# A change to a kernel

A Trainium2 kernel in raw Bass. Each change is traced through the code before it is run; then its result is given, and at the end why.

## The inputs

From the reference program:

~~~python
kernel_name = 'mk_seq_postln_d1_jaxref_r8_41af75'
~~~

The reference program's inputs, by name, type and shape:

~~~text
L0_attn_hidden_states: float32 [8, 512, 128]
L0_attn_W_in: float32 [512, 128]
L0_attn_conv_w: float32 [256, 4]
L0_attn_conv_b: float32 [256]
L0_attn_log_dt: float32 [256]
L0_attn_log_A_real: float32 [256, 8]
L0_attn_A_imag: float32 [256, 8]
L0_attn_C_re: float32 [256, 8]
L0_attn_C_im: float32 [256, 8]
L0_attn_D: float32 [256]
L0_attn_W_out: float32 [128, 256]
L0_ffn_gate_w: float32 [8, 128]
L0_ffn_gate_b: float32 [8]
L0_ffn_expert_bias: float32 [8]
L0_ffn_w1: float32 [8, 128, 512]
L0_ffn_b1: float32 [8, 512]
L0_ffn_w2: float32 [8, 512, 128]
L0_ffn_b2: float32 [8, 128]
~~~

## The kernel

This version passes the check below. Parts that the changes do not touch are left out, as marked.

~~~python
import math
from contextlib import ExitStack
import numpy as np
import concourse.bass as bass
from concourse import mybir
F32 = mybir.dt.float32
I32 = mybir.dt.int32
U32 = mybir.dt.uint32
ALU = mybir.AluOpType
ACT = mybir.ActivationFunctionType
AX = mybir.AxisListType
P = 128
BATCH, SEQ, DM = 8, 512, 128
CHAN, STATES, TAPS = 256, 8, 4
EXPERTS, DFF = 8, 512
TOKENS = BATCH * SEQ
CHUNK = P
CHUNKS = SEQ // CHUNK
TILES = TOKENS // P
PAIRS = TILES // 2
GH = 8
STRIPS, STRIP = 4, 32
PAIR = GH // STRIPS
GROUPS = CHAN // GH
LAGS = CHUNKS - 1
SCOLS = LAGS * BATCH
KLEN = CHUNK + 1
KROW = 2 * CHUNK
BLOCKS = TILES + EXPERTS - 1
REGION = TOKENS + P
EMPTY_ROW = EXPERTS // 2 * REGION
SLOT_ROWS = EMPTY_ROW + P
FILL_ROWS = 7
FILL_TURNS = SLOT_ROWS // P // FILL_ROWS
FILLS = (5, 5, 5, 4)
KINDS = EXPERTS + 1
MANY = 1000.0
EARLY_QUADS = 5
EARLY_BLOCKS = 12
assert EARLY_BLOCKS <= 4 * EARLY_QUADS - (EXPERTS - 1) and EARLY_BLOCKS % 4 == 0
QUADS = TILES // 4
SHORT_PAUSE, PAUSED_STORES = 128, 24
ROW = DM + 4
TOKEN_COL = DM
NO_TOKEN = 1 << 17
FCH = DFF // P
EPS = 1e-5
MAGIC = float(1.5 * 2 ** 23)
TWO_PI = 6.2831850
QUARTER = float(math.pi / 2)
TURN = float(1.0 / (2.0 * math.pi))
T_SLOTS = 8
LAG_ORDER = (3, 1, 2)
X_BANKS, Z_BANKS = (4, 5, 0, 1), (2, 3, 6, 7)
LEAD = 3
SN = PAIR * STATES
KERNEL_BANK, ROWS_AFTER = 1, 10
WARMING = 3
A_BATCH = 4
XPAD = TAPS - 1
FIRST = 2 * GH
EARLY = 14
UP_BANKS, SLOT_BANKS, DOWN_BANKS = (0, 1, 4, 5), (2, 3), (6, 7)
AHEAD = 2
HT_LEAD, F1_LEAD = 3, 2
ROWS_RING, OUT_RING, STAGE_RING, DEEP = 12, 12, 4, 4
X1_RING = 8
assert EARLY_BLOCKS == ROWS_RING and BLOCKS == 3 * ROWS_RING + 3
def wait_past(engine, semaphore, count):
    if not isinstance(count, int) or count > 0:
        engine.wait_ge(semaphore, count)
def wait_apart(engine, semaphore, count):
    if not isinstance(count, int) or count > 0:
        engine.wait_ge(semaphore, count)
        engine.nop(nofuse=True)
def build(nc, hidden_t, w_in_t, conv_w, conv_b, states, state_rows, d_skip, w_out, gate_w_t,
          gate_b, expert_bias, w1, b1, w2, b2, out):
    kext = nc.dram_tensor("kernel_rows", [CHAN, KROW], F32).ap()
    rows_dram = nc.dram_tensor("decay_and_turns", [2, P * SN], F32).ap()
    toeplitz = bass.AP(kext.tensor, 0, [[1, P], [KROW, CHAN], [1, CHUNK]])
    slots_dram = nc.dram_tensor("dispatched_rows", [SLOT_ROWS, ROW], F32).ap()
    out_rows = out.rearrange("b l d -> (b l) d")
    ctx = ExitStack()
    with ctx:
        def sb(name, shape, dt=F32):
            return ctx.enter_context(nc.sbuf_tensor(name, shape, dt))
        def sem(name):
            return ctx.enter_context(nc.semaphore(name))
        banks = ctx.enter_context(nc.psum_tensor("banks", [P, 8 * 512], F32))
        bank = [banks[:, i * 512:(i + 1) * 512] for i in range(8)]
        def backwards(i, at, count):
            return bass.AP(banks[:, :].tensor, i * 512 + at, [[8 * 512, P], [CHUNK, count], [-1, CHUNK]])
        X = sb("X", [P, CHAN, TILES])
        Z = sb("Z", [P, CHAN, TILES])
        BR = sb("BR", [P, 3 * 4096])
        CR = sb("CR", [P, GROUPS * KLEN])
        TR = sb("TR", [P, T_SLOTS * GH * CHUNK])
        RE = sb("RE", [P, 4096 + 3840])
        RW, EN = RE[:, 0:4096], RE[:, 4096:]
# ... lines 100 to 108 left out
        XT = sb("XT", [P, A_BATCH, XPAD + SEQ])
# ... lines 110 to 112 left out
        BC = Wx[:, :, :].rearrange("p t c -> p (t c)").rearrange("p (k m c) -> p k m c", k=2, m=4)
        V = Win[:, 0:2 * GH * SCOLS].rearrange("p (k h c) -> p k h c", k=2, h=GH)
# ... lines 115 to 132 left out
        LATE = 2048 + 384
        before = Win[:, 2 * GH * SCOLS:]
# ... lines 135 to 140 left out
        XG = EN[:, 2816:3328].rearrange("p (k h t) -> p k h t", k=2, h=GH)
        YT = EN[:, 3328:3840].rearrange("p (k c) -> p k c", k=2)
        GT = RW[:, 0:2048].rearrange("p (s k c) -> p s k c", s=2, k=4)
# ... lines 144 to 146 left out
        pause = RW[:, 2560:2560 + SHORT_PAUSE]
        X1 = TR[:, 0:4 * X1_RING * ROW].rearrange("p (s k c) -> p s k c", s=X1_RING, k=4)
        x1_tokens = TR[:, 0:4 * X1_RING * ROW].rearrange("p (t c) -> p t c", c=ROW)
        ssq = sb("ssq", [P, 2, 4])
        sd = sb("sd", [P, 2, 4])
        rs = sb("rs", [P, 2, 4])
        LG = EN[:, 3712:3744].rearrange("p (k e) -> p k e", k=4)
        first = EN[:, 3744:3776].rearrange("p (k e) -> p k e", k=4)
        top = EN[:, 3776:3784].rearrange("p (i k) -> p i k", i=2)
        def late(at, shape, dt=F32):
            view = CR[:, LATE + 768 + at:LATE + 768 + at + shape]
            return view if dt == F32 else view.bitcast(dt)
        pos = late(216, 4 * X1_RING, U32).rearrange("p (s k) -> p s k", s=X1_RING)
        posf = late(44, 4)
        ebase = EN[:, 2176:2184]
# ... lines 162 to 172 left out
        OH = EN[:, 0:80].rearrange("p (s e k) -> p s e k", s=2, e=EXPERTS)
# ... lines 174 to 183 left out
        XS = rows_home[:, 0:ROWS_RING * ROW].rearrange("p (s c) -> p s c", s=ROWS_RING)
        F = rows_home[:, 2048:2048 + OUT_RING * DM].rearrange("p (s c) -> p s c", s=OUT_RING)
        stage_home = Z[:, :, :].rearrange("p t c -> p (t c)")
        WS = stage_home[:, 0:STAGE_RING * DFF].rearrange("p (s c) -> p s c", s=STAGE_RING)
        HT = stage_home[:, 2048:2048 + DEEP * DFF].rearrange("p (s c) -> p s c", s=DEEP)
# ... lines 189 to 192 left out
        ers = stage_home[:, 4652:4652 + DEEP]
        x_pairs = X[:, :, :].rearrange("p c (h j b) -> p c h j b", h=2, b=BATCH)
        z_groups = Z[:, :, :].rearrange("p c t -> p (c t)").rearrange(
            "p (g h j b c) -> p h j g b c", g=GROUPS, h=2, j=2, b=BATCH)
        s_params = sem("params_loaded")
        s_win = sem("w_in_loaded")
        s_cw = sem("conv_loaded")
        s_late = sem("late_weights_loaded")
        s_xt = [sem(f"batch_loaded{k}") for k in range(A_BATCH)]
        s_pad = sem("padding_zeroed")
        s_wo = sem("output_weights_loaded")
# ... lines 204 to 254 left out
        s_ba = sem("state_turns_absolute")
        s_be = sem("state_decay_ready")
        s_t = [sem(f"toeplitz_loaded{k}") for k in range(T_SLOTS)]
        s_bc = sem("group_tables_ready")
        s_s = sem("states_summed")
        s_v = sem("states_ready")
        s_y = sem("group_done")
        s_yc = sem("mixer_output_copied")
        s_tp = sem("gated_transposed")
        s_gt = sem("gated_t_copied")
        s_o = sem("mixer_projected")
        s_sq = sem("squares_summed")
        s_sqrt = sem("root_table_loaded")
        s_sd = sem("deviation_ready")
        s_rs = sem("scale_ready")
        s_x1 = sem("x1_ready")
        s_lg = sem("logits_ready")
        s_top = sem("maxima_ready")
        s_empty = sem("empty_rows_ready")
        s_fill = sem("slots_emptied")
        s_pause = sem("pause_over")
        s_last = sem("last_empty_rows_ready")
        s_empties = sem("last_empty_rows_stored")
        s_pl = sem("places_step")
        s_oh = sem("one_hot_ready")
        s_upto = sem("one_hot_summed")
        s_cp = sem("counts_ready")
        s_pos = sem("positions_ready")
        s_be2 = sem("block_experts_ready")
        s_first = sem("block_rows_ready")
        s_sc = [sem(f"rows_dispatched{k}") for k in range(X1_RING)]
        s_rconst = sem("dispatch_constants_ready")
        s_cconst = sem("counting_constants_ready")
        s_oc = sem("one_hot_constants_ready")
        s_ew = sem("expert_weights_loaded")
        s_xs = [sem(f"slots_loaded{k}") for k in range(ROWS_RING)]
        s_ep = sem("slots_transposed")
        s_ext = sem("slots_t_copied")
        s_up = sem("hidden_summed")
        s_ws = [sem(f"first_weights_staged{k}") for k in range(STAGE_RING)]
        s_b1 = sem("first_biases_loaded")
        s_ht = sem("hidden_ready")
        s_dn = sem("expert_out_summed")
        s_f1 = sem("residual_added_to_block")
        s_f2 = sem("expert_bias_added")
        s_f3 = sem("expert_stats_ready")
        s_f4 = sem("expert_moments_ready")
        s_f5 = sem("expert_deviations_ready")
        s_f6 = sem("expert_scale_ready")
        s_f7 = sem("normalized_ready")
        s_out = [sem(f"out_stored{k}") for k in range(OUT_RING)]
        LOG_DT, LOG_A, A_IM, C_RE, C_IM = range(5)
        (DT, EA, AR, AI, TURNS, TH, EM1, ER, CM1, WR, WI, T1, T2, PP, QQ, AXX, AYY, MX, RAT, PHI, AMP, DEN, T3,
         T4) = range(24)
        def block_of(step, behind):
            n = step - behind
            return n if 0 <= n < BLOCKS else None
        def table_values(engine, which, n, last):
            return nc.values_load_multi_w_load_instructions(
                which[0:1, n:n + 4] if isinstance(n, int) else which[0:1, bass.ds(n, 4)], engines=[engine.engine], min_val=0, max_val=last,
                skip_runtime_bounds_check_because="the table is counted on the chip and clamped to its range")[1]
        def projected(slot, k):
            at = (k % 2) * (DM + EXPERTS)
            return bank[2 + slot * 2 + k // 2][:, at:at + DM + EXPERTS]
        def all_projected(slot, first_col, cols):
            pair = banks[:, (2 + slot * 2) * 512:(4 + slot * 2) * 512].rearrange("p (b c) -> p b c", b=2)
            return pair[:, :, 0:2 * (DM + EXPERTS)].rearrange("p b (k c) -> p b k c", k=2)[:, :, :, first_col:first_col + cols]
        def quad_of(step, behind):
            n = step - behind
            if not 0 <= n < QUADS:
                return None
            return n, n % 2, (n + A_BATCH) % BATCH
        def stage_weights(queue, n, e):
            wait_past(queue, s_up, n - (STAGE_RING - 1))
            queue.dma_start(WS[:, n % STAGE_RING, :], w1.rearrange("e d f -> (e d) f")[bass.ds(e * P, P), :])\
                 .then_inc(s_ws[n % STAGE_RING], 16)
        def load_batch(queue, b):
            slot = b % A_BATCH
            queue.dma_start(XT[:, slot, XPAD:], hidden_t[:, b, :]).then_inc(s_xt[slot], 16)
        block = ctx.enter_context(nc.Block(no_gpsimd_drain=True))
        @block.sync
        def _(sp):
# ... lines 337 to 339 left out
            sp.dma_start(cbias[:, :], conv_b.to_broadcast([P, CHAN])).then_inc(s_cb, 16)
            for b in range(2, A_BATCH):
                load_batch(sp, b)
            sp.dma_start(dskip[:, :], d_skip).then_inc(s_late, 16)
# ... lines 344 to 353 left out
            filled = 0
            for b in range(A_BATCH, BATCH):
                turns = FILLS[b - A_BATCH]
                sp.wait_ge(s_a, (b - A_BATCH) * 2 + 2)
                load_batch(sp, b)
                sp.dma_start(rows_of[:, filled:filled + turns, :],
# ... lines 360 to 365 left out
            def load_toeplitz(r, k):
                group = r * T_SLOTS + k
                if not isinstance(r, int):
                    sp.wait_ge(s_tm, group - (T_SLOTS - 1))
                sp.dma_start(Tring[:, k, :, :], toeplitz[:, bass.ds(group * GH, GH), :]).then_inc(s_t[k], 16)
            for k in range(T_SLOTS):
                load_toeplitz(0, k)
            sp.wait_ge(s_xb, PAIRS)
            sp.dma_start(w_out_d, w_out).then_inc(s_wo, 16)
            with sp.Fori(1, GROUPS // T_SLOTS) as r:
                for k in range(T_SLOTS):
                    load_toeplitz(r, k)
            sp.wait_ge(s_y, GROUPS)
            sp.dma_start(B1, b1).then_inc(s_b1, 16)
            sp.dma_start(W2.rearrange("p e q -> p (e q)"), w2).then_inc(s_ew, 16)
            sp.dma_start(B2.rearrange("p e d -> p (e d)"), b2.to_broadcast([P, EXPERTS * DM])).then_inc(s_ew, 16)
            for n in range(QUADS - A_BATCH):
                sp.wait_ge(s_o, n * 4 + 4)
                load_batch(sp, n)
            last_row = EMPTY_ROW
            def load_slots(n, row):
                slot, turn = n % ROWS_RING, n // ROWS_RING
                if turn:
                    old = n - ROWS_RING
                    sp.wait_ge(s_out[old % OUT_RING], (old // OUT_RING + 1) * 16)
                sp.dma_start(XS[:, slot, :], slots_dram[bass.ds(row, P), :]).then_inc(s_xs[slot], 16)
            sp.wait_ge(s_be2, 1)
            experts = table_values(sp, bexp, 0, EXPERTS - 1)
            for n in range(STAGE_RING):
                stage_weights(sp, n, experts[n])
            sp.wait_ge(s_first, 1)
            rows = table_values(sp, first_row, 0, last_row)
            sp.wait_ge(s_tp, QUADS * 4)
            for n in range(EARLY_QUADS):
                sp.wait_ge(s_sc[(n + A_BATCH) % BATCH], 64)
            for n in range(4):
                load_slots(n, rows[n])
            for g in range(4, BLOCKS, 4):
                if g == EARLY_BLOCKS:
                    sp.wait_ge(s_be2, 2)
                    sp.wait_ge(s_first, 2)
                    for n in range(EARLY_QUADS, QUADS):
                        sp.wait_ge(s_sc[(n + A_BATCH) % BATCH], 64)
                rows = table_values(sp, first_row, g, last_row)
                experts = table_values(sp, bexp, g, EXPERTS - 1)
                for k in range(min(4, BLOCKS - g)):
                    load_slots(g + k, rows[k])
                    stage_weights(sp, g + k, experts[k])
            for k in range(OUT_RING):
                sp.wait_ge(s_out[k], 16 * ((BLOCKS - 1 - k) // OUT_RING + 1))
        @block.gpsimd
        def _(pool):
            nc.gpsimd.memset(XT[:, :, 0:XPAD], 0.0).then_inc(s_pad, 1)
            nc.gpsimd.iota(jrow[:, :], [[1, KLEN]], base=0, channel_multiplier=0, allow_small_or_imprecise_dtypes=True)
            nc.gpsimd.iota(tau[:, :], [[CHUNK, LAGS]], base=CHUNK - 1, channel_multiplier=-1,
                           allow_small_or_imprecise_dtypes=True)\
              .then_inc(s_pad, 1)
            nc.gpsimd.memset(mask16[:, :], 1.0).then_inc(s_pstep, 1)
            nc.gpsimd.memset(empties, 0.0).then_inc(s_pstep, 1)
            pool.wait_ge(s_pstep, 2)
            nc.gpsimd.memset(empties.rearrange("p (n c) -> p n c", c=ROW)[:, :, TOKEN_COL].bitcast(U32), NO_TOKEN)\
              .then_inc(s_empty, 1)
            nc.gpsimd.affine_select(out=mask16[:, :], in_=mask16[:, :], compare_op=ALU.is_ge, fill=0.0, base=0,
                                    pattern=[[-STRIP // 2, 2], [-STRIP, STRIPS], [-STATES, PAIR]], channel_multiplier=1).then_inc(s_pstep, 1)
            pool.wait_ge(s_pstep, 3)
            nc.gpsimd.affine_select(out=mask16[:, :], in_=mask16[:, :], compare_op=ALU.is_ge, fill=0.0, base=STATES - 1,
                                    pattern=[[STRIP // 2, 2], [STRIP, STRIPS], [STATES, PAIR]], channel_multiplier=-1).then_inc(s_pstep, 1)
            pool.wait_ge(s_pstep, 4)
            nc.gpsimd.tensor_tensor(mask8[:, :], mask16[:, 0:GH], mask16[:, GH:2 * GH], ALU.add).then_inc(s_const, 1)
            nc.gpsimd.memset(Sel, 0.0).then_inc(s_sel0, 1)
            nc.gpsimd.memset(Kx[:, :, :], 0.0).then_inc(s_const, 1)
            nc.gpsimd.memset(ident[:, :], 1.0)
            nc.gpsimd.memset(epscol[:, :], EPS)
            nc.gpsimd.memset(quarter[:, :], QUARTER).then_inc(s_pstep, 1)
            pool.wait_ge(s_pstep, 5)
            nc.gpsimd.affine_select(out=ident[:, :], in_=ident[:, :], compare_op=ALU.is_equal, fill=0.0, base=0,
                                    pattern=[[-1, P]], channel_multiplier=1).then_inc(s_const, 1)
            def group_tables(r, k):
                g = r * 2 + k
                wait_apart(pool, s_s, g - 1)
                one = bass.ds(g, 1)
                falls = decay.rearrange("p m (s g n) -> p (m s) g n", s=STRIPS, g=GROUPS)[:, :, one, :].rearrange("p m g n -> p m (g n)")
                nc.gpsimd.tensor_tensor(
                    BC[:, k, 0:LAGS, :].rearrange("p m (s r n) -> p (m s) r n", s=STRIPS, r=2),
                    Btab[:, :, :, one, :, :].rearrange("p m s g r n -> p (m s) (g r) n"),
                    falls.unsqueeze(2).to_broadcast([P, LAGS * STRIPS, 2, SN]), ALU.mult).then_inc(s_bc, 1)
            pool.wait_ge(s_c, 2)
            nc.gpsimd.memset(ones, 1.0)
            nc.gpsimd.iota(erow, [[-1, EXPERTS]], base=EXPERTS, channel_multiplier=0, allow_small_or_imprecise_dtypes=True)
            def up_or_down(view, first_up, step_up, first_down, step_down):
                pairs = view.rearrange("p (q r) -> p r q", r=2)
                for r, at, step in ((0, first_up, step_up), (1, first_down, step_down)):
                    nc.gpsimd.iota(pairs[:, r, :], [[step, EXPERTS // 2]], base=at, channel_multiplier=0,
                                   allow_small_or_imprecise_dtypes=True)
            up_or_down(ebase, 0, REGION, 1 - REGION, -REGION)
            up_or_down(free_row, 0, REGION, 1 - REGION, -REGION)
            up_or_down(base[:, 0:EXPERTS], 0, REGION, REGION - P, REGION)
            up_or_down(back[:, 0:EXPERTS], -P, 0, P, 0)
            nc.gpsimd.memset(base[:, EXPERTS:], float(EMPTY_ROW))
            nc.gpsimd.memset(back[:, EXPERTS:], 0.0)
            nc.gpsimd.memset(row_steps[:, :, EXPERTS:], 0.0)
            for r, step in ((0, P), (1, -P)):
                nc.gpsimd.iota(row_steps[:, :, 0:EXPERTS].rearrange("p b (q r) -> p r b q", r=2)[:, r, :, :],
                               [[step, BLOCKS + 1], [0, EXPERTS // 2]], base=0, channel_multiplier=0,
                               allow_small_or_imprecise_dtypes=True)
            nc.gpsimd.iota(brow, [[1, BLOCKS + 1]], base=0, channel_multiplier=0, allow_small_or_imprecise_dtypes=True)
            pool.wait_ge(s_a, PAIRS)
            pool.wait_ge(s_bs, LAGS * 2)
            pool.wait_ge(s_be, LAGS)
            group_tables(0, 0)
            group_tables(0, 1)
            with pool.Fori(1, GROUPS // 2) as r:
                for k in range(2):
                    group_tables(r, k)
            pauses = [0]
            def apart(columns):
                pauses[0] += 1
                nc.gpsimd.memset(pause[:, 0:columns], 0.0).then_inc(s_pause, 1)
                pool.wait_ge(s_pause, pauses[0])
            def quad_ready(n):
                wait_apart(pool, s_pos, n + 1)
                wait_apart(pool, s_x1, n + 1)
            def dispatch(n, k):
                batch = (n + A_BATCH) % BATCH
                pool.indirect_dma_start(slots_dram, bass.IndirectOffsetOnAxis(pos[:, batch, k:k + 1], 0),
                                        X1[:, batch, k, :], None).then_inc(s_sc[batch], 16)
            def store(n):
                slot = n % OUT_RING
                wait_apart(pool, s_f7, n + 1)
                if n < PAUSED_STORES:
                    apart(SHORT_PAUSE)
                pool.indirect_dma_start(
                    out_rows, bass.IndirectOffsetOnAxis(XS[:, n % ROWS_RING, TOKEN_COL:TOKEN_COL + 1].bitcast(U32), 0),
                    F[:, slot, :], None, bounds_check=TOKENS - 1, oob_is_err=False).then_inc(s_out[slot], 16)
            nc.gpsimd.memset(before, 0.0).then_inc(s_cconst, 1)
            pool.wait_ge(s_cconst, 1)
            nc.gpsimd.affine_select(out=before, in_=before, compare_op=ALU.is_gt, fill=-1.0, base=0, pattern=[[1, P]],
                                    channel_multiplier=-1).then_inc(s_cconst, 1)
            pool.wait_ge(s_yc, GROUPS + LEAD)
            nc.gpsimd.memset(OH[:, :, :, 4], 0.0)
            nc.gpsimd.memset(carry, 1.0).then_inc(s_oc, 1)
            pool.wait_ge(s_oc, 1)
            nc.gpsimd.memset(carry.rearrange("p (e k) -> p e k", e=EXPERTS)[:, :, 0], 0.0).then_inc(s_oc, 1)
            nc.gpsimd.memset(cnt[:, 5, EXPERTS:], 0.0)
            nc.gpsimd.memset(cnt[:, 1, EXPERTS:], MANY)
            nc.gpsimd.memset(x1_tokens[:, :, TOKEN_COL + 1:], 0.0)
            nc.gpsimd.iota(x1_tokens[:, :, TOKEN_COL].bitcast(U32), [[P, TILES]], base=0, channel_multiplier=1)\
              .then_inc(s_rconst, 1)
            nc.gpsimd.iota(empty_at, [[0, 1]], base=EMPTY_ROW, channel_multiplier=1)
            nc.gpsimd.memset(empty_block, 0.0).then_inc(s_last, 1)
            pool.wait_ge(s_last, 1)
            nc.gpsimd.memset(empty_block[:, TOKEN_COL:TOKEN_COL + 1].bitcast(U32), NO_TOKEN).then_inc(s_last, 1)
            pool.wait_ge(s_last, 2)
            pool.wait_ge(s_fill, 16 * len(FILLS))
            pool.indirect_dma_start(slots_dram, bass.IndirectOffsetOnAxis(empty_at, 0), empty_block, None)\
                .then_inc(s_empties, 16)
            for n in range(QUADS):
                quad_ready(n)
                for k in range(4):
                    dispatch(n, k)
            pool.wait_ge(s_empties, 16)
            for n in range(BLOCKS):
                store(n)
        @block.scalar
        def _(act):
# ... lines 531 to 544 left out
            def c_decay(groups):
                for g in groups:
                    last = nc.scalar.activation(Ctab[:, g, :], jrow[:, :], ACT.Exp, scale=sm[:, AR, g:g + 1])
                last.then_inc(s_ce, 1)
# ... lines 549 to 553 left out
            def keep_z(i, k):
                n = i * 4 + k
                if n == PAIRS - 1:
                    act.wait_ge(s_zlast, 1)
                else:
                    act.wait_ge(s_a, n + 1)
                nc.scalar.activation(z_groups[:, k % 2, :, :, i * 2 + k // 2, :],
                                     bank[Z_BANKS[k]][:, :].rearrange("p (j g c) -> p j g c", j=2, c=GH), ACT.Copy)\
                  .then_inc(s_z, 1)
            def state_sines(i):
                for q, scale, bias in ((1, TWO_PI, 0.0), (0, -TWO_PI, quarter[:, :])):
                    rows = Btab[:, LAG_ORDER[i] - 1, :, :, q, :].rearrange("p s g n -> p (s g) n")
                    if i == 0:
                        act.wait_ge(s_bt, 2)
                    elif q:
                        act.wait_ge(s_bw, i * 6 + 6)
                        nc.scalar.activation(Btab[:, LAG_ORDER[i] - 1, :, :, 0, :].rearrange("p s g n -> p (s g) n"), rows, ACT.Abs)\
                          .then_inc(s_ba, 1)
                    else:
                        act.wait_ge(s_ba, i)
                    nc.scalar.activation(rows, rows, ACT.Sin, scale=scale, bias=bias).then_inc(s_bs, 1)
            def state_decay(lag):
                nc.scalar.activation(decay[:, lag, :], decay_row, ACT.Exp, scale=tau[:, lag:lag + 1]).then_inc(s_be, 1)
            def c_sines(half):
                part = turnsC[:, half * 16:half * 16 + 16, :].rearrange("p g j -> p (g j)")
                act.wait_ge(s_ct, half + 1)
                nc.scalar.activation(part, part, ACT.Sin, scale=TWO_PI).then_inc(s_cs, 1)
            def c_turns(half):
                act.wait_ge(s_phi, 1)
                for g in range(half * 16, half * 16 + 16):
                    last = nc.scalar.activation(turnsC[:, g, :], jrow[:, :], ACT.Identity, scale=sm[:, TURNS, g:g + 1],
                                                bias=sm[:, PHI, g:g + 1])
                last.then_inc(s_cl, 1)
# ... lines 587 to 616 left out
            def group_input(r, k):
                g = r * 2 + k
                wait_past(act, s_s, g - 1)
                nc.scalar.activation(XG[:, k, :, :], X[:, bass.ds(g * GH, GH), :], ACT.Silu).then_inc(s_xg, 1)
            def group_product(r, k):
                g = r * 2 + k
                wait_past(act, s_y, g - 1)
                act.wait_ge(s_tm, g + 1)
                later_first = backwards(k, CHUNK - 1, 2)
                nc.scalar.activation(YT[:, k, :].rearrange("p (j u) -> p j u", j=2), later_first, ACT.Copy).then_inc(s_yt, 1)
# ... lines 627 to 633 left out
            def gate_silu(r):
                part = Z[:, bass.ds(r * 2 * GH, 2 * GH), :].rearrange("p c t -> p (c t)")
                nc.scalar.activation(part, part, ACT.Silu).then_inc(s_zs, 1)
            def groups_and_gate(r):
                for k in range(2):
                    group_product(r, k)
                    group_input(r + 1, k)
                gate_silu(r + 1)
# ... lines 642 to 647 left out
            def copy_gated(s):
                at = quad_of(s, 0)
                if at:
                    n, slot, batch = at
                    wait_past(act, s_o, n * 4 - 4)
                    for j in range(2 if n else 1):
                        act.wait_ge(s_tp, n * 4 + (j * 2 + 2))
                        nc.scalar.activation(GT[:, slot, j * 2:j * 2 + 2, :].rearrange("p k c -> p (k c)"), bank[j],
                                             ACT.Copy).then_inc(s_gt, 1)
            def squares(s):
                at = quad_of(s, 1)
                if at:
                    n, slot, batch = at
                    wait_past(act, s_rs, n - 1)
                    for k in range(4):
                        act.wait_ge(s_o, n * 4 + (k // 2 * 2 + 2))
                        wait_past(act, s_sq, n * 4 + k)
                        nc.scalar.activation(square, projected(slot, k)[:, 0:DM], ACT.Square,
                                             accum_out=ssq[:, slot, k:k + 1]).then_inc(s_sq, 1)
            def deviation(s):
                at = quad_of(s, 1)
                if at:
                    n, slot, batch = at
                    act.wait_ge(s_sq, n * 4 + 4)
                    act.wait_ge(s_sqrt, 1)
                    nc.scalar.activation(sd[:, slot, :], ssq[:, slot, :], ACT.Sqrt, scale=1.0 / DM, bias=epscol[:, :])\
                      .then_inc(s_sd, 1)
            nc.scalar.activation(sd[:, 0, 0:1], epscol[:, :], ACT.Sqrt).then_inc(s_sqrt, 1)
            for s in range(QUADS + 1):
                if s not in (1, 2):
                    copy_gated(s)
# ... lines 679 to 682 left out
            def copy_slots(t, j):
                n = t * DEEP + j
                act.wait_ge(s_ep, n + 1)
                wait_past(act, s_up, n - (DEEP - 1))
                nc.scalar.activation(XsT[:, j % DEEP, :], bank[SLOT_BANKS[j % 2]][:, 0:P], ACT.Copy).then_inc(s_ext, 1)
            def expert_deviations(t, j, part):
                act.wait_ge(s_f4, t * DEEP + (j + 1))
                nc.scalar.activation(esd[:, part], emv[:, part, 1], ACT.Sqrt, bias=epscol[:, :]).then_inc(s_f5, 1)
            def bias_and_relu(t, j, experts):
                n = t * DEEP + j
                act.wait_ge(s_up, n + 1)
                wait_past(act, s_dn, n - (DEEP - 1))
                for c in range(FCH):
                    last = nc.scalar.activation(HT[:, j, c * P:c * P + P], bank[UP_BANKS[j]][:, c * P:c * P + P],
                                                ACT.Relu, bias=B1[:, bass.ds(experts[j] * FCH + c, 1)])
                last.then_inc(s_ht, 1)
            def hidden_turn(t, blocks, deviations):
                experts = table_values(act, bexp, t * DEEP, EXPERTS - 1)
                for j in range(DEEP):
                    if j < blocks - 1 or blocks == DEEP:
                        copy_slots(t, j + 1)
                    if j % 2 and deviations:
                        expert_deviations(t, j - DEEP, slice(j - 1, j + 1))
                    if j < blocks:
                        bias_and_relu(t, j, experts)
# ... lines 708 to 722 left out
        def _(dve):
            steps = [0]
            def done(instruction):
                steps[0] += 1
                instruction.then_inc(s_vstep, 1)
                dve.wait_ge(s_vstep, steps[0])
# ... lines 729 to 742 left out
            for i, factor, by in ((0, -1.0, 1), (1, TURN, 2)):
                stt(row_rates[:, i, :], row_params[:, 0, :], factor, row_params[:, by, :], ALU.mult, ALU.mult).then_inc(s_rdec, 1)
            done(ts(smt[:, 1, :], v(AI), 0.5, None, ALU.mult))
            done(nc.vector.tensor_copy(smt[:, 0, :], v(AI)))
            done(ts(sm[:, T1:T1 + 2, :], smt[:, :, :], MAGIC, MAGIC, ALU.add, ALU.subtract))
# ... lines 748 to 753 left out
            def bias(i, k):
                n = i * 4 + k
                dve.wait_ge(s_a, n + 1)
                b = bass.ds(i * 2 + k // 2, 1)
                tt(x_pairs[:, :, k % 2, :, b].rearrange("p c j b -> p j (c b)"),
                   bank[X_BANKS[k]][:, :].rearrange("p (j c) -> p j c", j=2),
                   cbias[:, :].unsqueeze(1).to_broadcast([P, 2, CHAN]), ALU.add).then_inc(s_xb, 1)
            def state_turns(i, step):
                lag = tau[:, LAG_ORDER[i] - 1:LAG_ORDER[i]]
                for half in range(2):
# ... lines 764 to 770 left out
                    elif step == 1:
                        ts(cosine, cosine, MAGIC, None, ALU.subtract).then_inc(s_bw, 1)
                    elif step == 2:
                        stt(sine, row, lag, cosine, ALU.mult, ALU.subtract).then_inc(s_bw, 1)
# ... lines 775 to 784 left out
            done(stt(v(EM1), v(TH), 2.0, v(T2), ALU.mult, ALU.mult))
            done(ts(v(ER), v(EM1), 1.0, None, ALU.add))
            dve.wait_ge(s_sin1, 1)
            done(stt(v(CM1), smt[:, 1, :], -2.0, smt[:, 1, :], ALU.mult, ALU.mult))
# ... lines 789 to 806 left out
            done(tt(v(T1), v(AXX), v(AYY), ALU.min))
            done(ts(v(T2), v(MX), 1e-35, None, ALU.max))
            done(nc.vector.reciprocal(v(T3), v(T2)))
            done(tt(v(RAT), v(T1), v(T3), ALU.mult))
            done(tt(v(T1), v(RAT), v(RAT), ALU.mult))
            ts(v(T3), v(T1), 1.0, None, ALU.add).then_inc(s_rat, 1)
            dve.wait_ge(s_rat, 1)
            done(tt(v(T1), v(EA), v(EA), ALU.mult))
# ... lines 815 to 819 left out
            dve.wait_ge(s_atan, 1)
            done(ts(v(PHI), v(PHI), TURN, None, ALU.mult))
            def reflect(condition, about):
                done(ts(v(T2), v(PHI), -2.0, about, ALU.mult, ALU.add))
                done(tt(v(T2), v(T2), v(T1), ALU.mult))
                done(tt(v(PHI), v(PHI), v(T2), ALU.add))
            done(tt(v(T1), v(AYY), v(AXX), ALU.is_gt))
            reflect(T1, 0.25)
            done(ts(v(T1), v(PP), 0.0, None, ALU.is_lt))
            reflect(T1, 0.5)
            done(ts(v(T1), v(QQ), 0.0, None, ALU.is_lt))
            reflect(T1, 0.0)
            dve.wait_ge(s_const, 1)
            ts(v(PHI), v(PHI), phase[:, :], None, ALU.add).then_inc(s_phi, 1)
            dve.wait_ge(s_hyp, 1)
            done(tt(v(AMP), v(T4), v(DEN), ALU.mult))
# ... lines 836 to 839 left out
            def c_fraction(half):
                dve.wait_ge(s_cl, half + 1)
                wait_past(dve, s_ct, half)
                part, whole = turnsC[:, half * 16:half * 16 + 16, :], wholeC
                done(ts(whole, part, MAGIC, MAGIC, ALU.add, ALU.subtract))
                tt(part, part, whole, ALU.subtract).then_inc(s_ct, 1)
            def c_table(half):
                part = slice(half * 16, half * 16 + 16)
                dve.wait_ge(s_ce, 2)
                dve.wait_ge(s_cs, half + 1)
                tt(Ctab[:, part, :], Ctab[:, part, :], turnsC[:, part, :], ALU.mult).then_inc(s_c, 1)
# ... lines 851 to 876 left out
            dve.wait_ge(s_const, 3)
            ts(centre[:, 0:DM], ident[:, :], 1.0 / DM, None, ALU.subtract).then_inc(s_ctr, 1)
            tt(gbias[:, 2, :], gbias[:, 0, :], gbias[:, 1, :], ALU.add)
            state_turns(1, 2)
# ... lines 881 to 890 left out
            for at, signal in ((slice(0, FIRST), s_xfirst), (slice(FIRST, CHAN), s_xb)):
                tt(x_pairs[:, at, 1, :, BATCH - 1:].rearrange("p c j b -> p j (c b)"),
                   bank[X_BANKS[3]][:, :].rearrange("p (j c) -> p j c", j=2)[:, :, at],
                   cbias[:, at].unsqueeze(1).to_broadcast([P, 2, at.stop - at.start]), ALU.add).then_inc(signal, 1)
            def states(r, k):
                g = r * 2 + k
                dve.wait_ge(s_s, g + 1)
                wait_past(dve, s_y, g - 1)
                shape = [P, STRIPS, PAIR, SCOLS]
                stt(V[:, k, :, :].rearrange("p (s h) c -> p s h c", s=STRIPS),
                    bank[6 + k][:, 0:PAIR * SCOLS].rearrange("p (h c) -> p h c", h=PAIR).unsqueeze(1).to_broadcast(shape),
                    sm[:, AMP, bass.ds(g, 1)],
                    mask8[:, :].rearrange("p (s h) -> p s h", s=STRIPS).unsqueeze(3).to_broadcast(shape), ALU.mult, ALU.mult)\
                    .then_inc(s_v, 1)
            def output(r, k):
                g = r * 2 + k
                group = X[:, bass.ds(g * GH, GH), :]
                gates = Z[:, bass.ds(g * GH, GH), :].rearrange("p h t -> p (h t)").rearrange("p (t h) -> p h t", h=GH)
                dve.wait_ge(s_zs, r + 1)
                dve.wait_ge(s_y, g + 1)
                tt(group, bank[4 + k][:, 0:GH * TILES].rearrange("p (h t) -> p h t", h=GH), gates, ALU.mult).then_inc(s_yc, 1)
            dve.wait_ge(s_gwp, 1)
            nc.vector.tensor_copy(centre[:, DM:], bank[2][:, 0:EXPERTS]).then_inc(s_gw, 1)
            def output_table(r, k):
                g = r * 2 + k
                wait_past(dve, s_y, g - 1)
                nc.vector.tensor_copy(BC[:, k, LAGS, :], Ctab[:, bass.ds(g, 1), 1:KLEN].rearrange("p g j -> p (g j)")).then_inc(s_cc, 1)
# ... lines 918 to 940 left out
            def scale(s):
                at = quad_of(s, 1)
                if at:
                    n, slot, batch = at
                    dve.wait_ge(s_sd, n + 1)
                    nc.vector.reciprocal(rs[:, slot, :], sd[:, slot, :]).then_inc(s_rs, 1)
            def each_expert(a):
                return a.unsqueeze(2).to_broadcast([P, 4, EXPERTS])
            def hot(slot):
                return OH[:, slot, :, 0:4].rearrange("p e k -> p k e")
            def choose(s):
                at = quad_of(s, 1)
                if at:
                    n, slot, batch = at
                    dve.wait_ge(s_o, n * 4 + 4)
                    dve.wait_ge(s_rs, n + 1)
# ... lines 957 to 974 left out
            def normalize_quad(s):
                at = quad_of(s, 1)
                if at:
                    n, slot, batch = at
                    tt(X1[:, batch, :, 0:DM].rearrange("p (b k) c -> p b k c", b=2), all_projected(slot, 0, DM),
                       rs[:, slot, :].rearrange("p (b k) -> p b k", b=2).unsqueeze(3).to_broadcast([P, 2, 2, DM]),
                       ALU.mult).then_inc(s_x1, 1)
            def places(s):
                at = quad_of(s, 2)
                if at:
                    n, slot, batch = at
                    dve.wait_ge(s_cp, n + 1)
                    wait_past(dve, s_pl, n * 4)
# ... lines 988 to 994 left out
                    dve.wait_ge(s_pl, n * 4 + 4)
                    stt(pos[:, batch, :], posf, -1.0, posf, ALU.mult, ALU.max).then_inc(s_pos, 1)
            c = lambda i: cnt[:, i, :]
            blocks, taken = c(1)[:, 0:EXPERTS], c(5)[:, 0:EXPERTS]
            def kinds_of(at, end):
                count = end - at
                shape = [P, count, KINDS]
                return (count, lambda a: a.unsqueeze(1).to_broadcast(shape), brow[:, 0:count].unsqueeze(2).to_broadcast(shape),
                        passed[:, 0:count, :], begun[:, 0:count, :], block_rows[:, 0:count, :])
            def blocks_by_expert(quads, at):
                if at:
                    done(ts(taken, c(3)[:, 0:EXPERTS], -1.0, float(EARLY_BLOCKS), ALU.mult, ALU.add))
                    done(stt(taken, taken, 0.0, blocks, ALU.max, ALU.min))
                dve.wait_ge(s_pl, quads * 4)
                done(stt(blocks, free_row, 1.0 / P, full_from[:, 1 if at else 0, :], ALU.mult, ALU.subtract))
                done(ts(blocks, blocks, MAGIC, MAGIC, ALU.add, ALU.subtract))
                if at:
                    done(tt(blocks, blocks, taken, ALU.subtract))
                done(nc.vector.tensor_tensor_scan(c(2), ones[:, 0:1].to_broadcast([P, KINDS]), c(1), 0.0, ALU.mult, ALU.add))
            def experts_of_blocks(at, end):
                count, each_kind, each_block, over, under, rows = kinds_of(at, end)
                tt(c(3), c(2), c(1), ALU.subtract)
                done(tt(over, each_kind(c(2)), each_block, ALU.is_le))
                tt(under, each_kind(c(3)), each_block, ALU.is_le)
                done(nc.vector.tensor_reduce(bexpf[:, 0:count], over, AX.X, ALU.add))
                ts(bexp[:, at:end], bexpf[:, 0:count], EXPERTS - 1.0, None, ALU.min).then_inc(s_be2, 2 if at else 1)
                if at:
                    done(tt(c(4), c(3), c(5), ALU.subtract))
            def rows_of_kinds(at, end):
                count, each_kind, each_block, over, under, rows = kinds_of(at, end)
                tt(c(4), c(4) if at else c(3), back, ALU.mult)
                done(tt(under, under, over, ALU.subtract))
                done(tt(c(4), c(4), base, ALU.add))
            def rows_of_blocks(at, end):
                count, each_kind, each_block, over, under, rows = kinds_of(at, end)
                done(tt(rows, row_steps[:, 0:count, :], each_kind(c(4)), ALU.add))
                done(tt(rows, rows, under, ALU.mult))
                done(nc.vector.tensor_reduce(bstart[:, 0:count], rows, AX.X, ALU.add))
                nc.vector.tensor_copy(first_row[:, at:end], bstart[:, 0:count]).then_inc(s_first, 1)
                dve.wait_ge(s_first, 2 if at else 1)
# ... lines 1035 to 1043 left out
            nc.vector.tensor_copy(GT[:, 0, 2:4, :].rearrange("p k c -> p (k c)"), bank[1]).then_inc(s_gt, 1)
            for s in range(QUADS + 2):
                places(s)
                scale(s)
                choose(s)
                normalize_quad(s)
                if s - 1 == EARLY_QUADS:
                    blocks_by_expert(EARLY_QUADS, 0)
                    experts_of_blocks(0, EARLY_BLOCKS)
                    rows_of_kinds(0, EARLY_BLOCKS)
# ... lines 1054 to 1056 left out
            def residual(n):
                slot = n % OUT_RING
                dve.wait_ge(s_dn, n + 1)
                wait_past(dve, s_out[slot], n // OUT_RING * 16)
                tt(F[:, slot, :], bank[DOWN_BANKS[n % 2]][:, 0:P], XS[:, n % ROWS_RING, 0:DM], ALU.add).then_inc(s_f1, 1)
            def scales_of(n):
                last = min(n + 1, BLOCKS - 1)
                part = slice(n % DEEP, last % DEEP + 1)
                dve.wait_ge(s_f5, n // 2 + 1)
                nc.vector.reciprocal(ers[:, part], esd[:, part]).then_inc(s_f6, 1)
            def second_bias(n, e):
                slot = n % OUT_RING
                dve.wait_ge(s_f1, n + (F1_LEAD + 1))
                tt(F[:, slot, :], F[:, slot, :], B2[:, bass.ds(e, 1), :].rearrange("p e d -> p (e d)"), ALU.add)\
                  .then_inc(s_f2, 1)
            def normalize(n):
                slot, deep = n % OUT_RING, n % DEEP
                dve.wait_ge(s_f6, n // 2 + 1)
                ts(F[:, slot, :], F[:, slot, :], emv[:, deep, 0:1], ers[:, deep:deep + 1], ALU.subtract, ALU.mult)\
                  .then_inc(s_f7, 1)
            def moments(n):
                slot, deep = n % OUT_RING, n % DEEP
                dve.wait_ge(s_f2, n + 1)
                nc.vector.bn_stats(est[:, deep, :], F[:, slot, :]).then_inc(s_f3, 1)
                wait_apart(dve, s_f3, n + 1)
                nc.vector.bn_aggr(emv[:, deep, :], est[:, deep, :]).then_inc(s_f4, 1)
            experts = table_values(dve, bexp, 0, EXPERTS - 1)
            for new in range(BLOCKS + 2):
# ... lines 1085 to 1092 left out
                if new < BLOCKS:
                    moments(new)
                    if new == 0:
                        blocks_by_expert(QUADS, EARLY_BLOCKS)
                    elif new == 1:
                        experts_of_blocks(EARLY_BLOCKS, BLOCKS + 1)
# ... lines 1099 to 1107 left out
        def _(pe):
            mm = nc.tensor.matmul
            def project_gates(k, j, slot):
                at = XPAD + (k % 2 * 2 + j) * CHUNK
                return mm(bank[Z_BANKS[k]][:, j * CHAN:(j + 1) * CHAN], XT[:, slot, at:at + CHUNK], Win[:, CHAN:],
                          start=True, stop=True)
            def project(i, k):
                n = i * 4 + k
                batch = i * 2 + k // 2
                slot = batch % A_BATCH
                pe.wait_ge(s_xt[slot], (batch // A_BATCH + 1) * 16)
                wait_past(pe, s_xb, n - 3)
                wait_past(pe, s_z, n - 3)
                if n >= ROWS_AFTER and X_BANKS[k] == KERNEL_BANK:
                    pe.wait_ge(s_kx, 2)
                def project_x(j):
                    chunk = k % 2 * 2 + j
                    for tap in range(TAPS):
                        at = chunk * CHUNK + tap
                        last = mm(bank[X_BANKS[k]][:, j * CHAN:(j + 1) * CHAN], XT[:, slot, at:at + CHUNK], Wx[:, tap, :],
                                  start=(tap == 0), stop=(tap == TAPS - 1))
                    return last
                def project_z(j):
                    return project_gates(k, j, slot)
# ... lines 1132 to 1171 left out
            def sum_states(r, k):
# ... lines 1173 to 1179 left out
                for lag in range(LAGS):
                    cols = SCOLS - lag * BATCH
                    for strip in range(STRIPS):
                        at = slice(strip * STRIP, (strip + 1) * STRIP)
                        last = mm(out_s[at, :, lag * BATCH:], BC[:, k % 2, lag, at],
                                  xg[:, strip * PAIR:(strip + 1) * PAIR, 0:cols], start=(lag == 0), stop=(lag == LAGS - 1))
                last.then_inc(s_s, 1)
            def convolve(r, k):
                g = r * T_SLOTS + k
                yt = bank[k % 2]
                xg = XG[:, k % 2, :, :]
                pe.wait_ge(s_xg, g + 1)
                pe.wait_ge(s_t[k], (r + 1) * 16)
                pe.wait_ge(s_yt, g + (LEAD - 1))
                for h in range(GH):
                    at, part = h // 4 * P, h % 4 * TILES
                    last = mm(yt[part:part + TILES, at:at + P], xg[:, h, :], Tring[:, k, h, :], start=True, stop=True)
                last.then_inc(s_tm, 1)
            def finish(r, k):
                g, slot = r * T_SLOTS + k, k % 2
                y = bank[4 + slot]
                pe.wait_ge(s_yt, g + (LEAD + 1))
                pe.wait_ge(s_yc, g + (LEAD - 1))
                for j in range(2):
                    mm(y[:, j * P:(j + 1) * P], YT[:, slot, j * P:(j + 1) * P], ident[:, :], start=(j == 0), stop=False,
                       is_transpose=True)
                pe.wait_ge(s_v, g + (LEAD + 1))
                pe.wait_ge(s_cc, g + 1)
                mm(y[:, 0:GH * TILES].rearrange("p (h t) -> p h t", h=GH)[:, :, BATCH:], BC[:, slot, LAGS, :],
                   V[:, slot, :, :], start=False, stop=True).then_inc(s_y, 1)
            pe.wait_ge(s_xb, PAIRS - 1)
# ... lines 1211 to 1230 left out
            def transpose_gated(s):
                at = quad_of(s, 0)
                if at:
                    n, slot, batch = at
                    for k in range(4):
                        wait_past(pe, s_gt, n * 2 + (k // 2 - 1))
                        for j in range(2):
                            at = (k % 2) * 256 + j * P
                            last = nc.tensor.transpose(bank[k // 2][:, at:at + P], X[:, j * P:j * P + P, batch + k * BATCH],
                                                       ident[:, :])
                        last.then_inc(s_tp, 1)
            def residual_projection(s):
                at = quad_of(s, 1)
                if at:
                    n, slot, batch = at
                    pe.wait_ge(s_wox, 1)
                    wait_past(pe, s_x1, n - 1)
                    wait_past(pe, s_sq, (n - 1) * 4)
                    pe.wait_ge(s_xt[batch % A_BATCH], 32 + 16 * (batch < A_BATCH))
                    for k in range(4):
                        at = XPAD + k * CHUNK
                        mm(projected(slot, k), XT[:, batch % A_BATCH, at:at + CHUNK], centre[:, :], start=(k % 2 == 0), stop=False)
            def gated_projection(s, half):
                at = quad_of(s, 1)
                if at:
                    n, slot, batch = at
                    pe.wait_ge(s_gt, n * 2 + half + 1 if n else 2)
                    for k in (half * 2, half * 2 + 1):
                        for j in range(2):
                            last = mm(projected(slot, k), GT[:, slot, k, j * P:j * P + P], Wo[:, j, :], start=False,
                                      stop=(k % 2 == 1 and j == 1))
                        last.then_inc(s_o, 1)
            def count(s):
                at = quad_of(s, 2)
                if at:
                    n, slot, batch = at
                    pe.wait_ge(s_oh, n + 1)
                    pe.wait_ge(s_oc, 2)
                    wait_past(pe, s_pl, (n - 1) * 4)
                    counted = bank[6 + slot][:, 0:40]
                    mm(counted, before[:, :], OH[:, slot, :, :].rearrange("p e k -> p (e k)"), start=True, stop=False)
                    pe.wait_ge(s_upto, n + 1)
                    mm(counted, ones[:, :], upto[:, slot, :], start=False, stop=True).then_inc(s_cp, 1)
# ... lines 1274 to 1287 left out
            def transpose_slots(r, m):
                n, slot = r * ROWS_RING + m, m % ROWS_RING
                pe.wait_ge(s_xs[slot], (r + (m // ROWS_RING + 1)) * 16)
                wait_past(pe, s_ext, n - 1)
                nc.tensor.transpose(bank[SLOT_BANKS[m % 2]][:, 0:P], XS[:, slot, 0:DM], ident[:, :]).then_inc(s_ep, 1)
            def up(r, m):
                n, stage = r * ROWS_RING + m, m % STAGE_RING
                pe.wait_ge(s_ws[stage], (r * (ROWS_RING // STAGE_RING) + (m // STAGE_RING + 1)) * 16)
                pe.wait_ge(s_ext, n + 1)
                wait_past(pe, s_ht, n + (HT_LEAD - 3))
                for c in range(FCH):
                    last = mm(bank[UP_BANKS[m % 4]][:, c * P:c * P + P], WS[:, stage, c * P:c * P + P], XsT[:, m % DEEP, :],
                              start=True, stop=True)
                last.then_inc(s_up, 1)
            def down(r, m, experts):
                n = r * ROWS_RING + m
                pe.wait_ge(s_ht, n + (HT_LEAD + 1))
                pe.wait_ge(s_f1, n + (F1_LEAD - 1))
                e = bass.ds(experts[m % 4], 1)
                for c in range(FCH):
                    last = mm(bank[DOWN_BANKS[m % 2]][:, 0:P], HT[:, m % DEEP, c * P:c * P + P],
                              W2[:, e, c * DM:(c + 1) * DM].rearrange("p e d -> p (e d)"),
                              start=(c == 0), stop=(c == FCH - 1))
                last.then_inc(s_dn, 1)
            pe.wait_ge(s_sq, (QUADS - 1) * 4)
            pe.wait_ge(s_x1, QUADS - 1)
            count(QUADS + 1)
            transpose_slots(0, 0)
# ... lines 1316 to 1318 left out
            pe.wait_ge(s_be2, 1)
            pe.wait_ge(s_sq, QUADS * 4)
            pe.wait_ge(s_x1, QUADS)
            transpose_slots(0, 2)
            up(0, 1)
            pe.wait_ge(s_pl, QUADS * 4)
            with pe.Fori(0, BLOCKS // ROWS_RING) as r:
                pe.wait_ge(s_be2, r + 1)
# ... lines 1327 to 1337 left out
_ORDER = ("hidden_t", "w_in_t", "conv_w", "conv_b", "states", "state_rows", "d_skip",
          "w_out", "gate_w_t", "gate_b", "expert_bias", "w1", "b1", "w2", "b2")
def kernel(**inputs):
# ... lines 1341 to 1345 left out
    def by_group(x):
        return x.reshape((GH, GROUPS) + x.shape[1:]).swapaxes(0, 1).reshape(x.shape)
    def by_state(x):
        x = x.reshape(STRIPS, PAIR, GROUPS, STATES).transpose(0, 1, 3, 2).reshape(STRIPS, 1, PAIR * STATES, GROUPS)
        return _np.concatenate([x, x], axis=1).reshape(P, GROUPS)
    def by_row(x):
        return x.reshape(STRIPS, PAIR, GROUPS, STATES).transpose(0, 2, 1, 3).reshape(P, SN)
# ... lines 1353 to 1377 left out
    for name in _ORDER:
        x = _np.ascontiguousarray(laid[name])
        arrays[name] = x
        args.append(nc.dram_tensor(name, x.shape, _mybir.dt.from_np(x.dtype), kind="ExternalInput").ap())
    args.append(nc.dram_tensor("out", (BATCH, SEQ, DM), F32, kind="ExternalOutput").ap())
# ... lines 1383 to 1386 left out
~~~

## The check

Each version is built for the chip and then run in the instruction-level simulator with its race detector on. The run must end, and the outputs must be finite and agree with the reference within bounds. A version can fail by a data race, a semaphore race, a deadlock, NaN or inf, wrong values, a read of memory that it has not written, or a refusal by the build. The simulator fills memory that was never written with NaN and refuses most reads of bytes that still belong to an earlier tile.

## Change 1, to the kernel above

~~~diff
--- before.py
+++ after.py
@@ -53,6 +53,7 @@
 LAG_ORDER = (3, 1, 2)
 X_BANKS, Z_BANKS = (4, 5, 0, 1), (2, 3, 6, 7)
 LEAD = 3
+IN_FLIGHT = 2
 SN = PAIR * STATES
 KERNEL_BANK, ROWS_AFTER = 1, 10
 WARMING = 3
@@ -282,7 +283,7 @@
         s_pos = sem("positions_ready")
         s_be2 = sem("block_experts_ready")
         s_first = sem("block_rows_ready")
-        s_sc = [sem(f"rows_dispatched{k}") for k in range(X1_RING)]
+        s_sc = [sem(f"rows_dispatched{k}") for k in range(IN_FLIGHT)]
         s_rconst = sem("dispatch_constants_ready")
         s_cconst = sem("counting_constants_ready")
         s_oc = sem("one_hot_constants_ready")
@@ -396,16 +397,16 @@
             sp.wait_ge(s_first, 1)
             rows = table_values(sp, first_row, 0, last_row)
             sp.wait_ge(s_tp, QUADS * 4)
-            for n in range(EARLY_QUADS):
-                sp.wait_ge(s_sc[(n + A_BATCH) % BATCH], 64)
+            for lane in range(IN_FLIGHT):
+                sp.wait_ge(s_sc[lane], EARLY_QUADS * 4 // IN_FLIGHT * 16)
             for n in range(4):
                 load_slots(n, rows[n])
             for g in range(4, BLOCKS, 4):
                 if g == EARLY_BLOCKS:
                     sp.wait_ge(s_be2, 2)
                     sp.wait_ge(s_first, 2)
-                    for n in range(EARLY_QUADS, QUADS):
-                        sp.wait_ge(s_sc[(n + A_BATCH) % BATCH], 64)
+                    for lane in range(IN_FLIGHT):
+                        sp.wait_ge(s_sc[lane], QUADS * 4 // IN_FLIGHT * 16)
                 rows = table_values(sp, first_row, g, last_row)
                 experts = table_values(sp, bexp, g, EXPERTS - 1)
                 for k in range(min(4, BLOCKS - g)):
@@ -487,8 +488,10 @@
                 wait_apart(pool, s_x1, n + 1)
             def dispatch(n, k):
                 batch = (n + A_BATCH) % BATCH
+                lane, turn = k % IN_FLIGHT, (n * 4 + k) // IN_FLIGHT
+                wait_past(pool, s_sc[lane], turn * 16)
                 pool.indirect_dma_start(slots_dram, bass.IndirectOffsetOnAxis(pos[:, batch, k:k + 1], 0),
-                                        X1[:, batch, k, :], None).then_inc(s_sc[batch], 16)
+                                        X1[:, batch, k, :], None).then_inc(s_sc[lane], 16)
             def store(n):
                 slot = n % OUT_RING
                 wait_apart(pool, s_f7, n + 1)
~~~

### Trace

1. The diff, hunk by hunk.
 - A constant `IN_FLIGHT = 2` is added.
 - `s_sc` shrinks from `X1_RING` = 8 semaphores to 2.
 - On the sync queue, five waits for 64 become two waits for `EARLY_QUADS * 4 // IN_FLIGHT * 16`. At `g == EARLY_BLOCKS`, three waits for 64 become two for `QUADS * 4 // IN_FLIGHT * 16`.
 - In `dispatch` on the GpSimd queue, `lane` and `turn` are computed, a `wait_past(pool, s_sc[lane], turn * 16)` is added, and the increment goes to `s_sc[lane]`. Buffers `pos`, `X1` and `slots_dram` keep their indices.

2. Constants. `TOKENS` = 8 * 512 = 4096, `TILES` = 32, `QUADS` = 8. Dispatch runs `for n in range(QUADS)` and `for k in range(4)`, so there are 32 indirect DMAs, each adding 16. `k % 2` sends 16 of them to each lane, and a lane ends at 256.

3. Names and ranges. `lane` is 0 or 1 and indexes a list of length 2. The printed remaining uses of `s_sc` are the two sync loops and `dispatch`, and all are altered. No printed line still indexes by batch, which would run to 7. The left-out parts of the vector, scalar and tensor blocks cannot be inspected for another use.

4. Turn numbers by hand.
 - n=0: k=0 gives lane 0, turn 0; k=1 gives lane 1, turn 1//2 = 0; k=2 gives lane 0, turn 1; k=3 gives lane 1, turn 3//2 = 1. The waits are none, none, 16, 16.
 - n=4: k=0 gives 16//2 = 8, a wait for 128; k=1 gives 17//2 = 8; k=2 and k=3 give 9, a wait for 144.
 - n=7: k=0 and k=1 give 14 (224); k=2 and k=3 give 15 (240).
 In each lane `turn` equals the number of DMAs already issued there, so each wait asks for exactly all its predecessors. `turn` is 0 for the first DMA of a lane, and `wait_past` skips a count of 0.

5. Can a lane reach a count through a mixture of increments? The Trainium skill on DMA warns that with two DMAs in flight on one semaphore, early engine completions of the later one can fill the count of the earlier. Here DMA j of a lane is issued only after the lane has reached 16·j, so at most one DMA per lane is in flight. The value 16·(j+1) therefore implies that DMAs 0 to j all landed in full. The two DMAs that may overlap stand on different semaphores. The warning does not bite.

6. The first sync wait: 5 * 4 // 2 * 16 = 160 per lane. Ten DMAs of a lane make 160. The last of the early quads, n=4, holds turns 8 and 9 in both lanes, so DMAs 0 to 9 of each lane are precisely quads 0 to 4. DMA 10 (n=5) is issued only after the pool has seen 160, so its early +1 increments cannot stand in for a late part of DMA 9. When sync passes, the early rows have landed, as the loads of the first 12 blocks need.

7. The second sync wait: 8 * 4 // 2 * 16 = 256 per lane, the sum of all 16. Quads 5 to 7 are included, and the earlier five are implied. This precedes `load_slots` for block 12, so later blocks read only after all rows are in DRAM. It stands before the loop's end, so all dispatch DMAs are waited for.

8. Could later increments race with the sync wait for 160? Sync may arrive late, when the lane is already at 176. The increments of a lane are totally ordered: each DMA is issued behind the pool's wait on the former one. A wait for at least 160 is thus met by a fixed prefix, and no clear of `s_sc` occurs in the printed lines. Only `dispatch` increments the two semaphores. No ambiguity in meeting it.

9. Does the pool hang on its own DMA? The wait in `dispatch` is on a DMA already issued earlier in the same queue, whose sources `X1` and `pos` were ready by `quad_ready`. Its completion needs no later pool instruction. The pool's next outside needs are `s_pos` and `s_x1` for quad n+1, produced by the vector engine. Those rest on batches loaded by `load_batch(sp, n)`, which stand on sync before the `s_sc` waits, and `stage_weights` for n = 0 to 3 has a count of at most 0 and does not wait. The last quads reach the pool without sync passing 160, so no cycle appears. The vector engine's second table, `blocks_by_expert(QUADS, EARLY_BLOCKS)`, follows `moments(0)`, which needs block 0 loaded; sync reaches that load after 160, with quads 0 to 4 only. This is the same dependency as before.

10. Instruction neighbours. For n ≥ 1, k=0 the queue has `wait_apart(s_pos)`, its nop, `wait_apart(s_x1)`, its nop, then the new `wait_ge` and the indirect DMA. For n=0, k=0 nothing is inserted. A plain `wait_ge` right before an indirect DMA is a legal form: `pool.wait_ge(s_fill, 16 * len(FILLS))` stands directly before the `empty_at` scatter. The nops that hold apart the readiness of `pos` and `X1` are still there.

11. Data in the buffers. Does the slower dispatch let `X1` or `pos` be overwritten while read? `batch = (n + A_BATCH) % BATCH` visits each of 8 slots once over 8 quads, and the ring is 8, so nothing in the printed dispatch phase reuses a slot. `XS` and `F` lie in `rows_home`, not in `TR`. The removed per-batch waits were only on sync, and step 7 shows their replacement covers all batches. The vector lines left out in `choose` cannot be read, but the X1 write in `normalize_quad` is to a fresh slot.

12. DRAM order. Dispatches of two lanes write to `slots_dram` rows taken from `pos`; the original left up to 32 in flight, and the new order is a subset of those schedules. The scatter of empty rows goes to rows from `EMPTY_ROW` on, and the pool still waits for `s_fill` before any dispatch. Stores begin after all dispatch instructions plus `s_empties`, as before; block 0's output merely waits longer.

13. Weighing. The counts are exact at both sync waits, each lane holds one DMA in flight, and no cycle arises. The riskiest access is sync's load of early blocks from `slots_dram` behind only two shared semaphores; it is closed by `wait_past(pool, s_sc[lane], turn * 16)`, which stops later quads' increments from filling 160. The residual doubt is an unseen use of `s_sc` in left-out lines. The forecast is a pass, with slower dispatch.

Verdict before the run: it passes the check (chance of passing: 90 in 100).

### Result

The version passed the check. It also gave the right result on a Trainium2 chip.

## Why change 1 passed

A near version failed with a semaphore race:

~~~text
SemaphoreRace: Pool (I-1063) waits for semaphore $202 rows_dispatched4 >= 16, which can be met by Pool (I-1057) (incremented it to 16) and also by Pool (I-1060) (incremented it to 32): on hardware the wait may pass after either.
~~~

From that version to this one:

~~~diff
--- before.py
+++ after.py
@@ -284,5 +284,5 @@
         s_be2 = sem("block_experts_ready")
         s_first = sem("block_rows_ready")
-        s_sc = [sem(f"rows_dispatched{k}") for k in range(X1_RING)]
+        s_sc = [sem(f"rows_dispatched{k}") for k in range(IN_FLIGHT)]
         s_rconst = sem("dispatch_constants_ready")
         s_cconst = sem("counting_constants_ready")
@@ -398,6 +398,6 @@
             rows = table_values(sp, first_row, 0, last_row)
             sp.wait_ge(s_tp, QUADS * 4)
-            for n in range(EARLY_QUADS):
-                sp.wait_ge(s_sc[(n + A_BATCH) % BATCH], 64)
+            for lane in range(IN_FLIGHT):
+                sp.wait_ge(s_sc[lane], EARLY_QUADS * 4 // IN_FLIGHT * 16)
             for n in range(4):
                 load_slots(n, rows[n])
@@ -406,6 +406,6 @@
                     sp.wait_ge(s_be2, 2)
                     sp.wait_ge(s_first, 2)
-                    for n in range(EARLY_QUADS, QUADS):
-                        sp.wait_ge(s_sc[(n + A_BATCH) % BATCH], 64)
+                    for lane in range(IN_FLIGHT):
+                        sp.wait_ge(s_sc[lane], QUADS * 4 // IN_FLIGHT * 16)
                 rows = table_values(sp, first_row, g, last_row)
                 experts = table_values(sp, bexp, g, EXPERTS - 1)
@@ -489,9 +489,8 @@
             def dispatch(n, k):
                 batch = (n + A_BATCH) % BATCH
-                if n * 4 + k >= IN_FLIGHT:
-                    n_old, k_old = divmod(n * 4 + k - IN_FLIGHT, 4)
-                    pool.wait_ge(s_sc[(n_old + A_BATCH) % BATCH], (k_old + 1) * 16)
+                lane, turn = k % IN_FLIGHT, (n * 4 + k) // IN_FLIGHT
+                wait_past(pool, s_sc[lane], turn * 16)
                 pool.indirect_dma_start(slots_dram, bass.IndirectOffsetOnAxis(pos[:, batch, k:k + 1], 0),
-                                        X1[:, batch, k, :], None).then_inc(s_sc[batch], 16)
+                                        X1[:, batch, k, :], None).then_inc(s_sc[lane], 16)
             def store(n):
                 slot = n % OUT_RING
~~~

The easiest break is the Pool waiting for an older scatter while a newer one is in flight on the same semaphore. In this version `lane, turn = k % IN_FLIGHT, (n * 4 + k) // IN_FLIGHT` and `wait_past(pool, s_sc[lane], turn * 16)` let a lane hold only one DMA in flight, because `turn` equals the number already issued there. Reaching `turn * 16` can only mean that all of them finished.

The near version had one semaphore per batch and waited with `pool.wait_ge(s_sc[(n_old + A_BATCH) % BATCH], (k_old + 1) * 16)`. For the third scatter, that is `rows_dispatched4 >= 16`, while the first two scatters of quad 0 were both outstanding on that semaphore. The message names the wait I-1063 and the two increments, I-1057 and I-1060. The Trainium skill on DMA states the rule: a DMA's 16 increments come from engines that finish independently, so two DMAs in flight on one semaphore can fill each other's count.

Sync's wait for `EARLY_QUADS * 4 // IN_FLIGHT * 16` = 160 holds for the same reason: the eleventh DMA of a lane is issued only after 160. In the original kernel sync waited for 64, the sum of all four scatters on a batch's semaphore, so no partial count mattered.

The trace in hindsight. The forecast was right. Steps 4 and 5 decided it: turns 0, 0, 1, 1 for quad 0, up to 15 for quad 7, and one DMA in flight per lane. Step 6 recounts correctly to 160, ten DMAs per lane.

Step 11's claim that `XS` and `F` lie apart from `TR` rests on the left-out definition of `rows_home`, a guess. Step 3 left open another use of `s_sc` in hidden lines; the pass shows that no hidden line breaks the check. That dispatch is slower was not run here.

To carry over. When a change limits how many DMAs are in flight by waiting on earlier ones, check that, at every wait for a partial count, each DMA on that semaphore that the wait does not count is ordered after the wait or after the completion of the DMAs that it counts, and that later waits for totals count whole prefixes.
